# A change to a kernel

A Trainium2 kernel in raw Bass. Each change is traced through the code before it is run; then its result is given, and at the end why.

## The inputs

From the reference program:

~~~python
kernel_name = 'mk_vit_tower_d1_tok_img768_r4_e5d518'
~~~

The reference program's inputs, by name, type and shape:

~~~text
x: float32 [16, 2, 128, 128]
L0_tok_proj_w: float32 [192, 512]
L0_tok_proj_b: float32 [192]
L0_tok_pos_emb: float32 [1, 64, 192]
L0_attn_in_proj_w: float32 [768, 192]
L0_attn_conv_w: float32 [384, 1, 4]
L0_attn_conv_b: float32 [384]
L0_attn_x_proj_w: float32 [80, 384]
L0_attn_dt_proj_w: float32 [384, 48]
L0_attn_dt_proj_b: float32 [384]
L0_attn_A_log: float32 [384, 16]
L0_attn_D: float32 [384]
L0_attn_out_proj_w: float32 [192, 384]
L0_attn_alpha: float32 [384]
L0_attn_feature_gating: float32 [384]
L0_ffn_gate_w: float32 [8, 192]
L0_ffn_w1: float32 [8, 512, 192]
L0_ffn_w2: float32 [8, 192, 512]
L0_ffn_w3: float32 [8, 512, 192]
L0_ffn_ws1: float32 [512, 192]
L0_ffn_ws2: float32 [192, 512]
L0_ffn_ws3: float32 [512, 192]
~~~

## The kernel

This version passes the check below. Parts that the changes do not touch are left out, as marked.

~~~python
import numpy as np
import concourse.bass as bass
import concourse.mybir as mybir
from concourse.alu_op_type import AluOpType as ALU
from contextlib import ExitStack
F32 = mybir.dt.float32
F32R = mybir.dt.float32r
I32 = mybir.dt.int32
U32 = mybir.dt.uint32
ACT = mybir.ActivationFunctionType
AX = mybir.AxisListType
B, C_IN, IMG, PATCH = 16, 2, 128, 16
S = (IMG // PATCH) ** 2
D = 192
DA, DB = 128, D - 128
# ... lines 16 to 18 left out
TT = T // 128
G = 2
# ... lines 21 to 23 left out
I = 384
# ... lines 25 to 43 left out
SLOT_TILES = (2 * T + E * 127) // 128
TILES = TT + SLOT_TILES
# ... lines 46 to 50 left out
def program(nc, xT_d, projT_d, projb_d, pos_d, inT_d, par_d, xpT_d, dtT_d, outT_d, gateT_d, w13T_d, w2T_d, out_d):
    ctx = ExitStack()
    with ctx:
# ... lines 54 to 143 left out
        ones = sb("ones", [128, 128])
        before = sb("before", [128, 128])
# ... lines 146 to 193 left out
        ps = ctx.enter_context(nc.psum_tensor("ps", [128, 8, 512], F32))
# ... lines 195 to 203 left out
        low_ok = sem("low_ok")
# ... lines 205 to 208 left out
        consts_ok = sem("consts_ok")
# ... lines 210 to 215 left out
        tail_x = [sem(f"tail_x{p}") for p in range(2)]
        xn_tr = sem("xn_tr")
# ... lines 218 to 261 left out
        op_mm = sem("op_mm")
        h1_ok = sem("h1_ok")
        zero_ok = sem("zero_ok")
        zero_st = sem("zero_st")
        ids_ok = sem("ids_ok")
        lg_mm = sem("lg_mm")
        lg_ok = sem("lg_ok")
        top_ok = sem("top_ok")
        lmax_ok = sem("lmax_ok")
        lexp_ok = sem("lexp_ok")
        mcum_ok = sem("mcum_ok")
        rank_mm = sem("rank_mm")
        pos_ok = sem("pos_ok")
        te_ok = sem("te_ok")
        scat_st = sem("scat_st")
        xs_ld = [sem(f"xs_ld{r}") for r in range(2)]
        xs_tr = sem("xs_tr")
        x_high_ok = sem("x_high_ok")
        x_low_ok = sem("x_low_ok")
        up_a = sem("up_a")
        up_c = sem("up_c")
        sa_ok = sem("sa_ok")
        hm_ok = sem("hm_ok")
        hm_tr = sem("hm_tr")
        hT_ok = sem("hT_ok")
        down_mm = sem("down_mm")
        ysb_ok = sem("ysb_ok")
        y_st = sem("y_st")
        info_ld = sem("info_ld")
        slots_ok = sem("slots_ok")
        token_ok = sem("token_ok")
        add_start = sem("add_start")
        spare_st = sem("spare_st")
        sum_st = sem("sum_st")
        def pair_bank(p):
            return ps[:, 2 * p + 1, 0:2 * D].rearrange("p (q d) -> p q d", q=2)
        def with_output_bank(t):
            return ps[:, FBANK if t % 2 else 5, 0:D] if t < TPG else pair_bank((t - TPG) // 2)[:, t % 2, :]
        ORDER = [(0, 0), (0, 1), (0, 2), (1, 0), (1, 1), (1, 2), (0, 3), (0, 4), (0, 5), (1, 3), (1, 4), (1, 5)]
        PROJ_BANK = [4, 5, 6, 7, 4, 5, 6, 5, 7, 4, 7, 4]
        YBANK, FBANK = 6, 7
        def of_unit(n):
            return n // (IC * SLICES), n // SLICES % IC, n % SLICES
        def unit_banks(n):
            return ps[:, 2 * (n % 2):2 * (n % 2) + 2, :]
        def summed_banks(z):
            return ps[:, 4 + z % 2, :]
        def stack_banks(z):
            return (5, 6) if z == 0 else (FBANK, 4 + z % 2)
        def half_stacked(z, half):
            return stacked[:, z % 2, :, 2 * half:2 * half + 2, :].rearrange("p j a c -> p j (a c)")
        def u_bank(z):
            return FBANK if z else 1
        def b_bank(g):
            return YBANK if g else 4
        def step_bank(g, i):
            return YBANK if g and i == 1 or i == 2 and not g else FBANK if g else 1 + i
        def yT(z):
            return xnT[:, z % 2, GT * (z // IC):GT * (z // IC + 1)]
        rows_v = rows_d.rearrange("(s p) d -> s p d", p=128)
# ... lines 322 to 335 stand in the diff
            if half == 0:
                act.activation(w13[:, e, 0, :], w13_raw[e][:, 0, :], ACT.Copy).then_inc(high_ok, 1)
                return
            slot = (ENDS.index(v) + 1) % STAGED
            if ENDS.index(v) >= STAGED:
                act.wait_ge(low_ok, ENDS[ENDS.index(v) - STAGED] + 1)
            act.activation(ends_high[DB:, slot, :], w13_raw[e][DB:, 1, :], ACT.Copy)
            act.activation(w13[0:DB, e, 2, :], w13_raw[e][0:DB, 1, :], ACT.Copy).then_inc(high_ok, 1)
        def low_part(eng, v):
            e, half = HALVES[v]
            eng.wait_ge(high_ok, v + 1)
            wait(eng, low_ok, v)
            rows, high = (slice(DB, 128), ends_high[DB:, (ENDS.index(v) + 1) % STAGED, :].bitcast(F32)) if half else (
                slice(0, 128), w13[:, e, 0, :].bitcast(F32))
            eng.tensor_tensor(w13[rows, e, 1 + half, :], w13_raw[e][rows, half, :], high,
                              ALU.subtract).then_inc(low_ok, 1)
        def wait(eng, signal, count):
            if not isinstance(count, int) or count > 0:
                eng.wait_ge(signal, count)
        def pair_x_bank(p):
            return FBANK if p else 4
        def pair_x(p):
            return (xnT[:, :, GT + 256 * p:GT + 256 * (p + 1)],
                    ps[:, pair_x_bank(p), :].rearrange("p (k n) -> p k n", k=2))
        def early_x(s):
            return xnT[:, :, 128 * s:128 * (s + 1)]
        def first_x(k):
            return ps[:, FBANK if k else 4, 0:256].rearrange("p (r n) -> p r n", r=2)
        block = ctx.enter_context(nc.Block())
        FIRST_STEP, CONVERTED = 1, 8
        LOOP_START = TT + 5
        assert (TILES - 2 - LOOP_START) % 2 == 0
        def stage_loop(eng, parts, last, behind):
            def step(s, r, ends):
                for lag, part in parts:
                    if not ends or 0 <= s + lag < TILES:
                        part(s + lag, (r + lag) % 2)
            for s in range(FIRST_STEP, LOOP_START):
                step(s, s % 2, True)
                behind(s)
            with eng.Fori(0, (TILES - 2 - LOOP_START) // 2) as j:
                for s in range(LOOP_START, LOOP_START + 2):
                    step(j * 2 + s, s % 2, False)
            for s in range(TILES - 2, last + 1):
                step(s, s % 2, True)
        @block.sync
        def _(sp):
            xT_v = xT_d.rearrange("(k p) t -> p k t", p=128)
            for t in range(TT):
                sp.dma_start(xT[:, :, 128 * t:128 * (t + 1)], xT_v[:, :, 128 * t:128 * (t + 1)]).then_inc(ld_x[t], 16)
            def load_half(v):
                e, half = HALVES[v]
                if half == 0:
                    sp.dma_start(w13_raw[e][:, 0, :], w13T_d[e, 0:DA, :]).then_inc(raw_ld[v], 16)
                else:
                    for rows in (slice(0, DB), slice(DB, 128)):
                        sp.dma_start(w13_raw[e][rows, 1, :], w13T_d[e, DA:D, :]).then_inc(raw_ld[v], 16)
            def store_c(g):
                sp.wait_ge(ssm_ok, g + 1)
                for h in range(2):
# ... lines 396 to 407 left out
            for z in range(0, SLOT_TILES, 4):
                end = min(z + 4, SLOT_TILES)
                sp.dma_start(rows_v[z:end].rearrange("s p d -> p s d"), zeros[:, 0:end - z, :]).then_inc(zero_st, 16)
# ... lines 411 to 427 left out
            for v in range(IN_SCAN):
# ... lines 429 to 468 left out
            def store_shared(first, end):
                sp.wait_ge(ysb_ok, end)
                sp.dma_start(sum_v[first:end].rearrange("s p d -> p s d"), h0[:, first:end, :]).then_inc(y_st, 16)
# ... lines 472 to 502 left out
        def inputs_of(eng, g, i):
            eng.wait_ge(dt_ok, IC * g + i + 1)
            end = dt[g][:, i, S - 1::S]
            eng.tensor_tensor(end, end, par[:, i, P_ALPHA:P_ALPHA + 1].to_broadcast([128, GB]), ALU.mult).then_inc(end_ok, 1)
# ... lines 507 to 509 left out
        def _(pool):
# ... lines 511 to 520 left out
            pool.affine_select(out=before[:, :], in_=before[:, :], compare_op=ALU.is_gt, fill=0.0, base=0,
                               pattern=[[1, 128]], channel_multiplier=-1).then_inc(consts_ok, 1)
            pool.memset(ones[:, :], 1.0).then_inc(consts_ok, 1)
            pool.iota(iota_i[:, :], pattern=[[1, SLOT_TILES]], base=0, channel_multiplier=0).then_inc(consts_ok, 1)
# ... lines 525 to 568 left out
            for v in range(IN_SCAN, BY_POOL - 1):
                low_part(pool, v)
            pool.wait_ge(low_ok, BY_POOL - 1)
            inverse_deviation(pool, chain, G + 1)
            pool.wait_ge(xn_ok, TPG * (G + 2))
            low_part(pool, BY_POOL - 1)
            pool.wait_ge(low_ok, BY_POOL)
# ... lines 576 to 596 left out
        def transposed_to_sbuf(act, n):
            g = n % G
            act.wait_ge(xn_tr, n + 1)
            banks, end = ((2, 3), DB) if n < G else ((4, FBANK), 128)
            act.activation(xnT[:, 0, g * GT:(g + 1) * GT], ps[:, banks[0], :], ACT.Copy).then_inc(xnT_ok, 1)
            act.activation(xnT[0:end, 1, g * GT:(g + 1) * GT], ps[0:end, banks[1], :], ACT.Copy).then_inc(xnT_ok, 1)
# ... lines 603 to 605 left out
        def _(act):
# ... lines 607 to 626 left out
            def projected(n):
                g, m = ORDER[n]
                act.wait_ge(in_mm, n + 1)
                if m < IC:
                    act.activation(hp[:, g, m, :, K - 1:],
                                   ps[:, PROJ_BANK[n], :].rearrange("p (b s) -> p b s", b=GB),
                                   ACT.Copy).then_inc(hidden_ok, 1)
                else:
                    act.activation(sg[:, g, m - IC, :], ps[:, PROJ_BANK[n], :],
                                   ACT.Copy if g else ACT.Silu).then_inc(hidden_ok, 1)
            def gate_ends(g):
                act.wait_ge(hidden_ok, 4 * IC + 1 if g else 3 * IC)
                for i in range(IC):
                    end = sg[:, g, i, S - 1::S]
                    last = act.activation(end, end, ACT.Copy, scale=par[:, i, P_FG:P_FG + 1])
# ... lines 642 to 656 left out
            def u_high_part(z):
                act.wait_ge(uT_mm, z + 1)
                act.activation(u_high[:, z % IC, :], ps[:, u_bank(z), :], ACT.Copy).then_inc(u_high_ok, 1)
            def u_low_copy(z):
                act.wait_ge(u_less_mm, z - IC)
                act.wait_ge(stack_mm, 2 * z)
                act.activation(u_low[:, :], ps[:, u_bank(z), :], ACT.Copy).then_inc(u_low_ok, 1)
            def u_stacked(z, half):
# ... lines 665 to 669 left out
                for k in range(2):
                    last = act.activation(half_stacked(z, half)[:, 2 * k:2 * k + 2, :],
                                          ps[:, stack_banks(z)[k], :].rearrange("p (j m) -> p j m", j=2), ACT.Copy)
# ... lines 673 to 691 left out
            def y_transposed(z):
# ... lines 693 to 695 left out
                act.activation(yT(z), summed_banks(z), ACT.Copy).then_inc(yT_ok, 1)
# ... lines 697 to 734 left out
            decays_of(4, lambda: u_stacked(2, 1))
            act.wait_ge(zero_st, 16 * -(-SLOT_TILES // 4))
            act.wait_ge(spare_st, 16)
            act.wait_ge(stack_mm, 2 * IC)
            dt_linear(1, 0)
            dt_softplus(1, slice(0, 1))
            for i in range(1, IC):
                dt_linear(1, i)
            dt_softplus(1, slice(1, IC))
            decays_of(5)
            y_transposed(1)
            u_high_part(3)
            decays_of(6, lambda: u_stacked(3, 0))
            u_stacked(3, 1)
            u_high_part(4)
            decays_of(7, lambda: u_low_copy(4))
            y_transposed(2)
            u_stacked(4, 0)
            decays_of(8, lambda: u_stacked(4, 1))
            projected(3 * IC)
            projected(3 * IC + 1)
            def gate_and_high():
                projected(3 * IC + 2)
                u_high_part(5)
            decays_of(9, gate_and_high)
            u_low_copy(5)
            y_transposed(3)
            u_stacked(5, 0)
            decays_of(10, lambda: u_stacked(5, 1))
            decays_of(11, lambda: y_transposed(4))
            act.wait_ge(hidden_ok, 4 * IC)
            act.activation(sg[:, 1, :, :], sg[:, 1, :, :], ACT.Silu).then_inc(hidden_ok, 1)
            gate_ends(1)
            for v in range(4):
                high_part(act, v)
            def x_high(s, r):
                wait(act, up_c, s - 1)
                if isinstance(s, int) and s < TT:
                    source = early_x(s)
                else:
                    act.wait_ge(xs_tr, s + (1 - TT))
                    source = ps[:, 4, 0:256].rearrange("p (k n) -> p k n", k=2)
                act.activation(xs_high[:, r, :, :], source, ACT.Copy).then_inc(x_high_ok, 1)
            def silu(s, r):
                act.wait_ge(up_a, s + 1)
                wait(act, hm_ok, s - 1)
                act.activation(sa[:, r, :], ps[:, r, :], ACT.Silu).then_inc(sa_ok, 1)
            def h_copy(s, r):
                act.wait_ge(hm_tr, s + 1)
                act.activation(hT[:, r, :, :], ps[:, 5, :].rearrange("p (c n) -> p c n", c=HC),
                               ACT.Copy).then_inc(hT_ok, 1)
            def behind(s):
                for v in converted_at(s):
                    high_part(act, v)
            y_transposed(G * IC - 1)
            act.wait_ge(xn_tr, G + 1)
            for k in range(2):
                act.activation(xs_high[:, :, k, :], first_x(k), ACT.Copy).then_inc(x_high_ok, 1)
            transposed_to_sbuf(act, G)
            for v in range(4, 6):
# ... lines 795 to 803 stand in the diff
            act.wait_ge(lmax_ok, 1)
            act.activation(sc[:, :, :], lg[:, :, :], ACT.Exp).then_inc(lexp_ok, 1)
            h_copy(0, 0)
            silu(1, 1)
            act.wait_ge(tail_x[1], 1)
            stage_loop(act, [(1, silu), (0, h_copy), (2, x_high)], TILES - 1, behind)
        @block.vector
        def _(dve):
            link = [0]
            def chain(ins):
                link[0] += 1
                ins.then_inc(dve_c, 1)
                dve.wait_ge(dve_c, link[0])
            def statistics(t, added):
                dve.wait_ge(added, t + 1)
                dve.bn_stats(stats[:, t, :], h0[:, t, :])
            def moments(g, added):
                tiles = range(TPG * g, TPG * (g + 1))
                dve.wait_ge(added, TPG * (g + 1))
                chain(dve.bn_stats(stats[:, tiles[-1], :], h0[:, tiles[-1], :]))
                for t in tiles:
                    last = dve.bn_aggr(mv[:, t, :], stats[:, t, :])
                last.then_inc(aggr_ok, 1)
            def summed_rows(g, add, added, last_norm=None):
                tiles = range(TPG * g, TPG * (g + 1))
                for t in tiles:
                    add(t)
                    if t > tiles[0]:
                        statistics(t - 1, added)
                    if last_norm and t == tiles[last_norm[1]]:
                        normed(last_norm[0])
                moments(g, added)
            def normed(n):
                dve.wait_ge(rstd_ok, n + 1)
                for t in range(TPG * (n % G), TPG * (n % G) + TPG):
                    dve.tensor_scalar(xn[:, t, 0:D], h0[:, t, :], mv[:, t, 0:1], rstd[:, t:t + 1],
                                      ALU.subtract, ALU.mult).then_inc(xn_ok, 1)
                    if n >= G and t % 2:
                        dve.wait_ge(xn_ok, TPG * n + t % TPG + 1)
                        dve.tensor_copy(xn[:, t - 1:t + 1, D:2 * DA], xn[:, t - 1:t + 1, DA:D]).then_inc(ends_ok, 1)
            dve.memset(hp[:, :, :, :, 0:K - 1].rearrange("p g i b s -> p (g i b) s"), 0.0).then_inc(pads_ok, 1)
            dve.wait_ge(ld_pos, 48)
            chain(dve.tensor_tensor(posb[:, :], posb[:, :], projb[:, :], ALU.add))
            dve.memset(decays[:, :, :, :, :, 0].rearrange("p r a b n -> p (r a b n)"), 0.0).then_inc(starts_ok, 1)
            def embedded(t):
                dve.wait_ge(patch_mm, t + 1)
                dve.tensor_tensor(h0[:, t, :], ps[:, t % 2, 0:D], posb[:, :], ALU.add).then_inc(h0_ok, 1)
            summed_rows(0, embedded, h0_ok)
            dve.wait_ge(consts_ok, 3)
            chain(dve.tensor_copy(iota[:, :], iota_i[:, :]))
            normed(0)
            summed_rows(1, embedded, h0_ok)
            normed(1)
            dve.tensor_scalar(steps[:, :], iota[:, 0:TT], 128.0, None, ALU.mult)
            dve.memset(msum[:, :, 0:1], 0.0)
            dve.tensor_scalar(same_expert[:, :, :], iota[:, 0:TT + 1].unsqueeze(1).to_broadcast([128, E, TT + 1]),
                              0.0, None, ALU.is_gt)
            dve.wait_ge(ld_par, 48)
            def scan_coefficients(g):
                dve.wait_ge(xp_mm, g + 1)
# ... lines 864 to 910 left out
            dve.wait_ge(xn_tr, G)
# ... lines 912 to 1063 left out
            def tile_counts():
# ... lines 1065 to 1072 left out
                chain(dve.tensor_tensor_scan(tend[:, :], ones[:, 0:E], ntile[:, :], 0.0, ALU.mult, ALU.add))
# ... lines 1074 to 1081 left out
                chain(dve.tensor_reduce(posf[:, :, :], hot[:, :, :, :], AX.X, ALU.add))
                dve.tensor_copy(pos_i[:, :, :], posf[:, :, :]).then_inc(pos_ok, 1)
            def tile_experts():
                chain(dve.tensor_tensor(tcmp[:, :, :], iota[:, :].unsqueeze(2).to_broadcast([128, SLOT_TILES, E]),
                                        tend[:, :].unsqueeze(1).to_broadcast([128, SLOT_TILES, E]), ALU.is_ge))
                chain(dve.tensor_reduce(tef[:, :], tcmp[:, :, :], AX.X, ALU.add))
                chain(dve.tensor_scalar(tef[:, :], tef[:, :], float(E - 1), None, ALU.min))
                dve.tensor_copy(te[:, :], tef[:, :]).then_inc(te_ok, 1)
            def slot_weights():
                dve.wait_ge(info_ld, 16)
                dve.tensor_copy(token[:, :], info[:, :, TOKEN - 2 * DA])
                for k, same in enumerate((ALU.is_equal, ALU.not_equal)):
                    last = dve.tensor_tensor(chosen[:, k, :], info[:, :, FIRST_EXPERT - 2 * DA], tef[:, :], same)
                chain(last)
                for k in range(2):
                    last = dve.tensor_tensor(chosen[:, k, :], chosen[:, k, :], info[:, :, WEIGHT + k - 2 * DA],
                                             ALU.mult)
                chain(last)
                dve.tensor_tensor(weight[:, :], chosen[:, 0, :], chosen[:, 1, :], ALU.add).then_inc(slots_ok, 1)
                dve.wait_ge(slots_ok, 1)
            def x_low(s, r):
                dve.wait_ge(x_high_ok, s + 1)
                if isinstance(s, int) and s < TT:
                    source = early_x(s)
                else:
                    source = ps[:, 4, 0:256].rearrange("p (k n) -> p k n", k=2)
                dve.tensor_tensor(xs_low[:, r, :, :], source, xs_high[:, r, :, :].bitcast(F32),
                                  ALU.subtract).then_inc(x_low_ok, 1)
            def gated(s, r):
                dve.wait_ge(up_c, s + 1)
                dve.wait_ge(sa_ok, s + 1)
                dve.tensor_tensor(hm[:, r, :], ps[:, 2 + r, :], sa[:, r, :], ALU.mult).then_inc(hm_ok, 1)
            def result(s, r):
                dve.wait_ge(down_mm, s + 1)
                if isinstance(s, int) and s < TT:
                    dve.tensor_tensor(h0[:, s, :], ps[:, 6 + r, 0:D], h0[:, s, :], ALU.add).then_inc(ysb_ok, 1)
                    return
                if not isinstance(s, int) or s >= TT + 2:
                    dve.wait_ge(sum_st, s * 16 + -16 * (TT + 1))
                n = slice(s - TT, s - TT + 1) if isinstance(s, int) else bass.ds(s + -TT, 1)
                dve.tensor_tensor(ysb[:, r, :], ps[:, 6 + r, 0:D], weight[:, n].to_broadcast([128, D]),
                                  ALU.mult).then_inc(ysb_ok, 1)
            def behind(s):
                if s == 1:
                    tile_experts()
                if s == TT - 1:
                    slot_weights()
                for v in low_at(s):
                    low_part(dve, v)
            gated_sum(G * IC - 2)
            normed(G)
            for v in range(IN_SCAN):
                low_part(dve, v)
            gated_sum(G * IC - 1)
            dve.wait_ge(cs_ok, UNITS - 1)
            dve.wait_ge(xnT_ok, 2 * (G + 1))
            dve.wait_ge(x_high_ok, 2)
            for k in range(2):
                dve.tensor_tensor(xs_low[:, :, k, :], first_x(k), xs_high[:, :, k, :].bitcast(F32),
                                  ALU.subtract).then_inc(x_low_ok, 1)
# ... lines 1142 to 1155 stand in the diff
            shifted_logits()
            one_hots()
            token_weights()
# ... lines 1159 to 1164 stand in the diff
        @block.tensor
        def _(pe):
            def transposes(n):
                g = n % G
                banks, end = ((2, 3), DB) if n < G else ((4, FBANK), 128)
                if n == 1:
                    pe.wait_ge(xnT_ok, 2)
                if n == G:
                    pe.wait_ge(yT_ok, G * IC - 1)
                    pe.wait_ge(h1_ok, TPG)
                for q in range(TPG):
                    pe.wait_ge(xn_ok, TPG * n + q + 1)
                    pe.transpose(ps[:, banks[0], 128 * q:128 * (q + 1)], xn[:, TPG * g + q, 0:DA], ident[:, :])
                if n >= G:
                    pe.wait_ge(ends_ok, 2)
                for q in range(TPG):
                    last = pe.transpose(ps[0:end, banks[1], 128 * q:128 * (q + 1)],
                                        xn[:, TPG * g + q, DA:DA + end], ident[:, :])
                last.then_inc(xn_tr, 1)
            def last_transposes(p):
                out = ps[:, pair_x_bank(p), :].rearrange("p (k q n) -> p k q n", k=2, q=2)
                for q in range(2):
                    t = TPG + 2 * p + q
                    pe.wait_ge(xn_ok, G * TPG + t + 1)
                    pe.transpose(out[:, 0, q, :], xn[:, t, 0:DA], ident[:, :])
                pe.wait_ge(ends_ok, p + 3)
                for q in range(2):
# ... lines 1192 to 1197 stand in the diff
                if t >= 2:
                    pe.wait_ge(h0_ok, t - 1)
                for k in range(PK):
                    last = pe.matmul(ps[:, t % 2, 0:D], xT[:, k, 128 * t:128 * (t + 1)], projT[:, k, :],
                                     start=(k == 0), stop=(k == PK - 1))
                last.then_inc(patch_mm, 1)
                if t == TPG + 1:
                    pe.wait_ge(ident_ok, 2)
                    transposes(0)
            PROJ_FREE = {4: 1, 5: 2, 7: 3}
            def project_first(n):
                g, m = ORDER[n]
                if n in PROJ_FREE:
                    pe.wait_ge(hidden_ok, PROJ_FREE[n])
                if n == 2 * IC:
                    pe.wait_ge(dt_lin, IC)
                if n == 2 * IC + 1:
                    pe.wait_ge(stacked_ok, 4)
                if n == 3 * IC:
                    pe.wait_ge(stacked_ok, 10)
                if n == 3 * IC + 2:
                    pe.wait_ge(hidden_ok, 3 * IC + 1)
                pe.matmul(ps[:, PROJ_BANK[n], :], inTa[:, 128 * m:128 * (m + 1)], xnT[:, 0, GT * g:GT * (g + 1)],
                          start=True, stop=False)
            def project_second(n):
                g, m = ORDER[n]
                pe.matmul(ps[:, PROJ_BANK[n], :], inTb[:, 128 * m:128 * (m + 1)], xnT[0:DB, 1, GT * g:GT * (g + 1)],
                          start=False, stop=True).then_inc(in_mm, 1)
            def project(n):
                project_first(n)
                project_second(n)
            def coefficients(g, i):
                if g and i == 0:
                    pe.wait_ge(hidden_ok, 2 * IC + 1)
                pe.wait_ge(h_ok, IC * g + i + 1)
                last = pe.matmul(ps[0:XP, YBANK if g else 0, :], xpT[:, i, :], hid[g][:, i, :],
                                 start=(i == 0), stop=(i == IC - 1))
                if i == IC - 1:
                    last.then_inc(xp_mm, 1)
            def b_transposes(g):
                pe.wait_ge(ssm_ok, g + 1)
                rows = slice(ROW_B, ROW_B + N)
                for q in range(TPG):
                    last = pe.transpose(ps[:, YBANK if g else 0, N * q:N * (q + 1)], ssm[rows, g, 128 * q:128 * (q + 1)],
                                        ident[rows, rows])
                last.then_inc(bt_mm, 1)
            def b_copies(g):
                pe.wait_ge(b_parts_ok, g + 1)
                pe.wait_ge(copies_ok, 10)
                if g:
                    pe.wait_ge(dt_lin, IC + 2)
                else:
                    pe.wait_ge(hidden_ok, 2 * IC)
                width = TPG * N
                for j in range(BLOCKS):
                    for part in range(2):
                        last = pe.matmul(ps[:, b_bank(g), width * j:width * (j + 1)],
                                         spread_b[:, j, BLOCK * (1 - part):BLOCK * (1 - part) + 128],
                                         b_parts[:, part, :], start=(part == 0), stop=(part == 1), skip_group_check=True)
# ... lines 1257 to 1263 left out
                        pe.wait_ge(dt_lin, IC + 1)
                elif i == 2:
                    pe.wait_ge(stacked_ok, 2)
                else:
                    pe.wait_ge(ssm_ok, 1)
                pe.matmul(ps[:, step_bank(g, i), :], dtT[:, 128 * i:128 * (i + 1)], ssm[0:R, g, :],
                          start=True, stop=True).then_inc(dt_mm, 1)
            def u_transposes(z):
                pe.wait_ge(u_ok, z + 1)
                if z == IC:
                    pe.wait_ge(dt_lin, IC * G)
                elif z == G * IC - 1:
                    pe.wait_ge(hidden_ok, 3 * IC + 2)
                elif z == 2:
                    pe.wait_ge(hidden_ok, 3 * IC)
                elif z:
                    pe.wait_ge(stacked_ok, 2 * z)
                for q in range(TPG):
                    last = pe.matmul(ps[:, u_bank(z), 128 * q:128 * (q + 1)], u[:, z % IC, 128 * q:128 * (q + 1)],
                                     ident[:, :], start=(q == 0), stop=True, is_transpose=True,
                                     skip_group_check=True)
                last.then_inc(uT_mm, 1)
            def u_less_high(z):
                pe.wait_ge(u_high_ok, z + 1)
                pe.wait_ge(diag_ok, 1)
                pe.matmul(ps[:, u_bank(z), :], minus[:, :], u_high[:, z % IC, :], start=False, stop=True,
                          skip_group_check=True).then_inc(u_less_mm, 1)
            def u_copies(z, half):
                if half:
                    pe.wait_ge(stacked_ok, 2 * z + 1)
                else:
                    pe.wait_ge(u_high_ok, z + 1)
                    pe.wait_ge(u_low_ok, z + 1)
                    if z == 0:
                        pe.wait_ge(hidden_ok, 2 * IC)
                    elif z == 1:
                        pe.wait_ge(stacked_ok, 2)
                    else:
                        pe.wait_ge(yT_ok, z - 1)
                tokens = slice(256 * half, 256 * (half + 1))
                for j in range(BLOCKS):
                    o = ps[:, stack_banks(z)[j // 2], 256 * (j % 2):256 * (j % 2 + 1)]
                    pe.matmul(o, spread_u[:, j, 2 * BLOCK:], u_high[:, z % IC, tokens], start=True, stop=False,
                              skip_group_check=True)
                    last = pe.matmul(o, spread_u[:, j, 0:128], u_low[:, tokens], start=False, stop=True,
                                     skip_group_check=True)
                last.then_inc(stack_mm, 1)
            pe.wait_ge(xnT_ok, 2)
            pe.wait_ge(ld_par, 48)
            for n in range(IC):
                project(n)
            transposes(1)
            pe.wait_ge(xnT_ok, 2 * G)
            for n in range(IC, 2 * IC):
                project(n)
            pe.wait_ge(ld_mid, 80)
            pe.wait_ge(h0_ok, TT)
            for i in range(IC):
                coefficients(0, i)
            time_step_product(0, 0)
# ... lines 1324 to 1331 stand in the diff
                    pe.wait_ge(scan_ok, n - 1)
                if s in (0, 2):
                    pe.wait_ge(stacked_ok, 2 * (IC * g + i) + 1 + s // 2)
                if i == 0:
                    if g:
                        pe.wait_ge(diag_dve, len(BUILT_BY_DVE) + s + 1)
                    elif s in BUILT_BY_POOL:
                        pe.wait_ge(diag_pool, BUILT_BY_POOL.index(s) + 1)
                    else:
                        pe.wait_ge(diag_dve, BUILT_BY_DVE.index(s) + 1)
                for j in range(BLOCKS):
                    for q in range(2):
                        rows = slice(64 * q, 64 * (q + 1))
                        last = pe.matmul(
                            unit_banks(n)[:, q, :].rearrange("p (n j t) -> p j n t", n=NH, j=BLOCKS)[:, j, :, :],
                            stacked[rows, (IC * g + i) % 2, j, s % TPG, :],
                            diagB[rows, s, j, :, :].rearrange("p n t -> p (n t)"),
                            start=True, stop=True, skip_group_check=True)
                last.then_inc(dbu_mm, 1)
            def summed(n):
                z, s = n // SLICES, n % SLICES
                pe.wait_ge(cs_ok, n + 1)
                if s == 0:
                    if z >= 2:
                        pe.wait_ge(yT_ok, z - 1)
                    elif z == 0:
                        pe.wait_ge(diag_dve, len(BUILT_BY_DVE))
                    if z == G * IC - 2:
                        pe.wait_ge(hidden_ok, 4 * IC)
                    if z == G * IC - 1:
                        pe.wait_ge(h1_ok, TPG - 1)
                t = s % TPG
                for c in range(NH):
                    last = pe.matmul(summed_banks(z)[:, 128 * t:128 * (t + 1)],
                                     states[:, n % SLOTS, 128 * c:128 * (c + 1)], ident[:, :],
                                     start=(s == 0 and c == 0), stop=True, is_transpose=True,
                                     skip_group_check=True)
                last.then_inc(nsum_mm, 1)
            def sum_bank_free(z):
                if z:
                    pe.wait_ge(y_ok, z)
                else:
                    pe.wait_ge(b_parts_ok, G)
                if z == 1:
                    pe.wait_ge(diag_dve, len(BUILT_BY_DVE) + SLICES)
            def time_order(z):
                pe.wait_ge(yT_ok, z + 1)
                for q in range(TPG):
                    last = pe.matmul(ps[:, YBANK, 128 * q:128 * (q + 1)], yT(z)[:, 128 * q:128 * (q + 1)], ident[:, :],
                                     start=(q == 0), stop=True, is_transpose=True, skip_group_check=True)
                last.then_inc(ysum_mm, 1)
            def output(t):
                if t == 0:
                    pe.wait_ge(y_ok, IC)
                    pe.wait_ge(stacked_ok, 2 * G * IC)
                    pe.wait_ge(yT_ok, IC + 1)
                if t >= 2:
                    pe.wait_ge(h1_ok, t - 1)
                for i in range(IC):
                    last = pe.matmul(with_output_bank(t), sg[:, 0, i, 128 * t:128 * (t + 1)], outT[:, i, :],
                                     start=(i == 0), stop=(i == IC - 1))
                last.then_inc(op_mm, 1)
            def pair_output(p, chunks):
                pe.wait_ge(y_ok, IC + chunks[-1] + 1)
                pe.wait_ge(scan_ok, UNITS - 1 + p)
                for q in range(2):
                    t = 2 * p + q
                    for i in chunks:
                        last = pe.matmul(with_output_bank(TPG + t), sg[:, 1, i, 128 * t:128 * (t + 1)], outT[:, i, :],
                                         start=(q == 0 and i == 0), stop=True, skip_group_check=True)
# ... lines 1402 to 1423 left out
                    project_second(2 * IC + (5, 7, 8).index(n))
                if n in (9, 10, 11):
                    coefficients(1, n - 9)
                if n == 12:
                    b_transposes(1)
                if n in (14, 27, 31, 40, 47):
                    sum_bank_free((14, 27, 31, 40, 47).index(n))
                    time_order((14, 27, 31, 40, 47).index(n))
                if n in (15, 16, 17):
                    time_step_product(1, n - 15)
                if n == 18:
                    b_copies(1)
                if n in (30, 32, 33):
                    project_first(3 * IC + (30, 32, 33).index(n))
                if n in (31, 33, 34):
                    project_second(3 * IC + (31, 33, 34).index(n))
                if n in (39, 40, 41, 42):
                    output(n - 39)
            def logits(g):
                if g == 0:
                    pe.wait_ge(xnT_ok, 2 * (G + 1))
                    pe.wait_ge(x_low_ok, 2)
                    pe.wait_ge(yT_ok, G * IC)
                for t in range(TPG * g, TPG * (g + 1)):
                    if g and t % 2 == 0:
                        pe.wait_ge(tail_x[(t - TPG) // 2], 1)
                    o = ps[:, 5 - g, (t - TPG * g) * E:(t - TPG * g + 1) * E]
                    pe.matmul(o, xnT[:, 0, 128 * t:128 * (t + 1)], gateTa[:, :], start=True, stop=False)
                    last = pe.matmul(o, xnT[0:DB, 1, 128 * t:128 * (t + 1)], gateTb[:, :], start=False, stop=True)
                last.then_inc(lg_mm, 1)
            def x_transposes(s, r):
                if isinstance(s, int) and s < TT:
                    return
                pe.wait_ge(xs_ld[r], s * 8 + (16 - 8 * r - 8 * TT))
                pe.wait_ge(x_low_ok, s)
                pe.transpose(ps[:, 4, 0:128], xs[:, r, 0:DA], ident[:, :])
                pe.transpose(ps[:, 4, 128:256], xs[:, r, DA:], ident[:, :]).then_inc(xs_tr, 1)
            def expert(weights, s):
                if isinstance(s, int) and s < TT:
                    return weights[:, 0]
                n = slice(s - TT, s - TT + 1) if isinstance(s, int) else bass.ds(s + -TT, 1)
                return weights[:, 1:E + 1][:, pe.value_load(te[0:1, n], min_val=0, max_val=E - 1)]
            def up_half(s, r, we, c):
                high, low = xs_high[:, r, :, :], xs_low[:, r, :, :]
                o = ps[:, 2 * c + r, :]
                wh, wl, ends = (we[:, k, c * HID:(c + 1) * HID] for k in range(3))
                pe.matmul(o, high[:, 0, :], wh, start=True, stop=False)
                pe.matmul(o, high[:, 0, :], wl, start=False, stop=False)
                pe.matmul(o, low[:, 0, :], wh, start=False, stop=False)
                pe.matmul(o, low[:, 0, :], wl, start=False, stop=False)
                pe.matmul(o, high[:, 1, :], ends, start=False, stop=False)
                return pe.matmul(o, low[:, 1, :], ends, start=False, stop=True)
            def up_first(s, r, we):
                pe.wait_ge(x_low_ok, s + 1)
                wait(pe, hm_ok, s - 1)
                up_half(s, r, we, 0).then_inc(up_a, 1)
            def up_second(s, r, we):
                up_half(s, r, we, 1).then_inc(up_c, 1)
            def up_around(s, r):
# ... lines 1483 to 1491 stand in the diff
                for c in range(HC):
                    last = pe.transpose(ps[:, 5, 128 * c:128 * (c + 1)], hm[:, r, 128 * c:128 * (c + 1)], ident[:, :])
                last.then_inc(hm_tr, 1)
            def down(s, r):
                we = expert(w2, s)
                pe.wait_ge(hT_ok, s + 1)
                wait(pe, ysb_ok, s - 1)
                for c in range(HC):
                    last = pe.matmul(ps[:, 6 + r, 0:D], hT[:, r, c, :], we[:, c * D:(c + 1) * D],
                                     start=(c == 0), stop=(c == HC - 1))
                last.then_inc(down_mm, 1)
            def ranks():
                pe.wait_ge(mcum_ok, 1)
                pe.wait_ge(consts_ok, 3)
                o = ps[:, 4, 0:E * (TT + 1)]
                pe.matmul(o, ones[:, :], mcum[:, :, :].rearrange("p e t -> p (e t)"), start=True, stop=True)
                pe.matmul(o.rearrange("p (e t) -> p e t", e=E)[:, :, 0:TT], before[:, :], msum[:, :, 1:],
                          start=False, stop=True, skip_group_check=True).then_inc(rank_mm, 1)
            def behind(s):
                if s == TT - 2:
                    pe.wait_ge(te_ok, 1)
                    pe.wait_ge(ld_w2, 16 * E)
                    pe.wait_ge(low_ok, len(HALVES))
            shared = w13[:, 0]
            summed(UNITS - 3)
            summed(UNITS - 2)
            pair_output(0, range(IC - 1))
            summed(UNITS - 1)
            transposes(G)
            sum_bank_free(G * IC - 1)
            time_order(G * IC - 1)
            pair_output(1, range(IC - 1))
            for p in range(2):
                pair_output(p, range(IC - 1, IC))
            pe.wait_ge(ld_w2s, 16)
            pe.wait_ge(low_ok, IN_SCAN)
            pe.wait_ge(x_low_ok, 2)
            up_first(0, 0, shared)
            up_second(0, 0, shared)
            logits(0)
            for p in range(2):
                last_transposes(p)
            logits(1)
            pe.wait_ge(h1_ok, TPG + 2)
            up_first(1, 1, shared)
            pe.wait_ge(lg_ok, 1)
            h_transposes(0, 0)
            ranks()
            up_second(1, 1, shared)
            down(0, 0)
            stage_loop(pe, [(1, up_around), (0, down)], TILES - 2, behind)
            h_transposes(TILES - 1, (TILES - 1) % 2)
            down(TILES - 1, (TILES - 1) % 2)
_ARRAYS = ("xT", "projT", "projb", "pos", "inT", "params", "xpT", "dtT", "outT", "gateT", "w13T", "w2T")
def kernel(x, L0_tok_proj_w, L0_tok_proj_b, L0_tok_pos_emb, L0_attn_in_proj_w, L0_attn_conv_w, L0_attn_conv_b,
           L0_attn_x_proj_w, L0_attn_dt_proj_w, L0_attn_dt_proj_b, L0_attn_A_log, L0_attn_D, L0_attn_out_proj_w,
           L0_attn_alpha, L0_attn_feature_gating, L0_ffn_gate_w, L0_ffn_w1, L0_ffn_w2, L0_ffn_w3,
           L0_ffn_ws1, L0_ffn_ws2, L0_ffn_ws3):
    import concourse.bacc as bacc
# ... lines 1551 to 1582 left out
~~~

## The check

Each version is built for the chip and then run in the instruction-level simulator with its race detector on. The run must end, and the outputs must be finite and agree with the reference within bounds. A version can fail by a data race, a semaphore race, a deadlock, NaN or inf, wrong values, a read of memory that it has not written, or a refusal by the build. The simulator fills memory that was never written with NaN and refuses most reads of bytes that still belong to an earlier tile.

## Change 1, to the kernel above

~~~diff
--- before.py
+++ after.py
@@ -322,14 +322,16 @@
         sum_v = out_d.rearrange("(s p) d -> s p d", p=128)
         HALVES = [(0, 0), (0, 1), (1, 0), (1, 1), (2, 0), (2, 1), (5, 0), (5, 1), (3, 1), (3, 0), (4, 0), (4, 1),
                   (6, 0), (6, 1), (7, 0), (7, 1), (8, 0), (8, 1)]
-        IN_SCAN, BY_POOL = 2, 5
+        IN_SCAN, BY_POOL, LAST_CONVERTED = 2, 5, 5
         ENDS = [v for v in range(len(HALVES)) if HALVES[v][1]]
         def converted_at(s):
             first = CONVERTED + 2 * (s - FIRST_STEP)
             return range(first, min(first + 2, len(HALVES)))
         def low_at(s):
             first = BY_POOL + 2 + 2 * (s - FIRST_STEP)
-            return range(first, min(first + 2, len(HALVES)))
+            if s > LAST_CONVERTED:
+                return range(0)
+            return range(first, len(HALVES) if s == LAST_CONVERTED else first + 2)
         def high_part(act, v):
             e, half = HALVES[v]
             act.wait_ge(raw_ld[v], 16 * (1 + half))
@@ -795,9 +797,10 @@
                 high_part(act, v)
             silu(0, 0)
             x_high(2, 0)
-            act.wait_ge(xn_tr, G + 2)
-            out, x = pair_x(0)
-            act.activation(out, x, ACT.Copy).then_inc(tail_x[0], 1)
+            for p in range(2):
+                act.wait_ge(xn_tr, G + 2 + p)
+                out, x = pair_x(p)
+                act.activation(out, x, ACT.Copy).then_inc(tail_x[p], 1)
             for v in range(6, 8):
                 high_part(act, v)
             act.preload_act_table_set("natural_log_exp_and_others")
@@ -1142,14 +1145,10 @@
             second_rows()
             normed(G + 1)
             gated(0, 0)
-            x_low(2, 0)
-            dve.wait_ge(xn_tr, G + 3)
-            out, x = pair_x(1)
-            dve.tensor_copy(out, x).then_inc(tail_x[1], 1)
             read_logits(0)
             largest(0)
             largest_at(0)
-            low_part(dve, BY_POOL)
+            x_low(2, 0)
             read_logits(1)
             largest(1)
             largest_at(1)
@@ -1159,6 +1158,7 @@
             tile_counts()
             slots()
             gated(1, 1)
+            low_part(dve, BY_POOL)
             low_part(dve, BY_POOL + 1)
             result(0, 0)
             stage_loop(dve, [(2, x_low), (1, gated), (0, result)], TILES - 1, behind)
@@ -1192,6 +1192,12 @@
                     t = TPG + 2 * p + q
                     last = pe.transpose(out[:, 1, q, :], xn[:, t, DA:2 * DA], ident[:, :])
                 last.then_inc(xn_tr, 1)
+            def kept_busy(bank, count):
+                for _ in range(count):
+                    pe.matmul(ps[:, bank, 0:128], ones[:, :], ones[:, :], start=True, stop=True,
+                              skip_group_check=True)
+            pe.wait_ge(consts_ok, 3)
+            kept_busy(FBANK, 8)
             pe.wait_ge(ld_proj, 16)
             for t in range(TT):
                 pe.wait_ge(ld_x[t], 16)
@@ -1324,8 +1330,11 @@
             b_transposes(0)
             time_step_product(0, 1)
             b_copies(0)
+            kept_busy(3, 8)
             u_transposes(0)
+            kept_busy(3, 4)
             u_copies(0, 0)
+            kept_busy(3, 4)
             def inputs(n):
                 g, i, s = of_unit(n)
                 if n >= 2:
@@ -1483,9 +1492,12 @@
                 we = expert(w13, s)
                 up_first(s, r, we)
                 h_transposes(s - 1, 1 - r)
-                if not isinstance(s, int) or s + 1 < TILES:
+                first_routed = isinstance(s, int) and s + 1 == TT
+                if not first_routed and (not isinstance(s, int) or s + 1 < TILES):
                     x_transposes(s + 1, 1 - r)
                 up_second(s, r, we)
+                if first_routed:
+                    x_transposes(s + 1, 1 - r)
             def h_transposes(s, r):
                 pe.wait_ge(hm_ok, s + 1)
                 wait(pe, hT_ok, s)
~~~

### Trace

1. The diff in order:
   - `LAST_CONVERTED = 5` and a new `low_at`: which DVE steps do the low parts (`low_ok`, `high_ok`, `ends_high`, `w13`).
   - ACT copies both token pairs: banks 4 and FBANK (7) into `xnT`, with `tail_x[0]` and `tail_x[1]`.
   - DVE loses `wait_ge(xn_tr, G + 3)` and the pair 1 copy. `x_low(2, 0)` moves behind `largest_at(0)`.
   - `low_part(dve, BY_POOL)` moves behind `gated(1, 1)`.
   - PE gains `kept_busy`: 8 matmuls into bank 7 at the start, then 8, 4 and 4 into bank 3.
   - `up_around` issues the first routed `x_transposes` after `up_second`.

2. Constants. T = 16·64 = 1024, so TT = 8 and TPG = 4. SLOT_TILES = 3064 // 128 = 23, so TILES = 31 and LOOP_START = 13. HALVES has 18 entries. ENDS = [1, 3, 5, 7, 8, 11, 13, 15, 17].

3. `low_at` by hand. s=1 gives 7, 8; s=2 gives 9, 10; s=3 gives 11, 12; s=4 gives 13, 14. s=5 gives range(15, 18), and s≥6 gives nothing. With 0..4 done early and 5, 6 done before the loop, each of 0..17 occurs once. PE's `wait_ge(low_ok, len(HALVES))` at s=6 still reaches 18.

4. Does low part 17 at s=5 block DVE for good? It needs `high_ok` 18. ACT's `converted_at(5)` is 16, 17, so ACT reaches 18 in its own `behind(5)`. That needs step 5 of ACT: `silu(6)`, `h_copy(5)`, `x_high(7)`, whose inputs come from DVE's step 5 or earlier. ACT's wait for 17's staging slot is at most `low_ok` 16, which DVE gives before it stops at 17. Had DVE gone on to step 6, `x_low(8)` would need `x_high_ok` 9 from ACT's step 6, behind the same conversions. No cycle arises.

5. Does the later `low_part(dve, 5)` starve ACT? ACT runs `high_part` 6 and 7 before `silu(1, 1)`, and DVE's `gated(1, 1)` needs that silu. `high_part(7)` has ENDS index 3 and waits for `ENDS[3 - STAGED] + 1`. STAGED's value is left out. At 1 this would be `low_ok` 6 and a deadlock, but the slot formula `% STAGED` would then be a constant, so the rotation implies at least 2. At 2 the wait is `low_ok` 4, given by the pool. The slot of 5 is then rewritten by v=8, which waits `low_ok` 6 in ACT's `behind(1)`. DVE gives that after `gated(1, 1)`, which needs only earlier ACT work. Whether an SP load waits on `low_ok` is in left-out lines; the printed ones show none.

6. The ACT pair copies. `xn_tr` counts: transposes 0, 1, G give 3; `last_transposes(0)` gives 4 and `(1)` gives 5. `wait_ge(xn_tr, G + 2 + p)` asks 4, then 5. PE's second `last_transposes` waits `xn_ok` 15, 16 and `ends_ok` 4, all from DVE's `normed(G + 1)`, which precedes `gated(0, 0)`. It waits on nothing from ACT's tail copies, so ACT's second wait ends.

7. Bank 7 around the moved copy. Before it, PE's `logits(0)` waited `xnT_ok` 6, so ACT's earlier FBANK read is over. After it, PE's next FBANK write is `down(1, 1)`, behind `logits(1)`, which waits `tail_x[1]` at t=6. Bank 4 is rewritten by `logits(1)` only after `tail_x[0]`. The target `xnT[:, :, 768:1024]` last held `yT`, read by PE's `time_order(G * IC - 1)`, issued before the transposes that raise `xn_tr`; the Trainium skill's TensorE page says matmuls start and complete in program order.

8. Readers of that new ACT data. PE's logits wait `tail_x`. ACT itself waits `tail_x[1]` before the loop, so `x_high(6)` reads finished bytes. DVE's `x_low(6)` waits `x_high_ok` 7, raised after that wait. The DVE write it used to rely on is therefore replaced by an ordered one.

9. What went with the removed DVE wait? `read_logits(1)` follows PE's `logits(1)`, which is itself behind `last_transposes`. Between, DVE handles group 0 logits in bank 5, which PE next writes in `h_transposes(0, 0)` behind `lg_ok`. The bodies of `read_logits` and `largest` are left out. `x_low(2, 0)` touches no PSUM; it waits `x_high_ok` 3, raised by ACT before its tail copies. ACT's `x_high(2, 0)` waited `up_c` 1, so overwriting `xs_low[:, 0]` follows PE's last read of tile 0. Its increment remains the third on `x_low_ok`, before PE's `up_first(2)` asks 3.

10. `kept_busy` operands. `ones` is [128, 128], memset by the pool. The three printed `consts_ok` increments are `before`, `ones` and iota, so 3 means all of them. `ranks` still uses `ones` as a matmul operand near the end, so its bytes stay. The output is 128 fp32 columns, within one bank. No printed pool line before them waits on PE; lines 511-520 are left out.

11. `kept_busy(FBANK, 8)`: bank 7 has no earlier user, and its next writer is `PROJ_BANK[3]` on PE with start=True.

12. `kept_busy(3, ...)`: is bank 3 open to another engine? `transposes(1)` wrote it and ACT read it with `xnT_ok` to 4; PE has waited `xnT_ok` 2·G = 4. Group 0 uses banks 1, 2, 6 for `step_bank`, 4 for `b_bank`, 0 for coefficients and b transposes, 1 for `u_bank(0)`, and 5, 6 for `stack_banks(0)`. Bank 3 returns with `unit_banks(1)`, after all three calls. The PSUM page confines a start's clear to its own bank, so bank 1 keeps its bits.

13. `up_around` at s=7: `first_routed` is true, so `x_transposes(8, 0)` runs once, after `up_second`. It waits `xs_ld[0]` 64+16−64 = 16 and `x_low_ok` 8, from DVE's step 5. ACT's `x_high(8)` waits `up_c` 7 and `xs_tr` 1, both reached. At s=8 the old order holds; at s=30 neither branch runs. In the rolled loop `isinstance` is false, so the routed branch is the old one.

14. Weighing. No printed line yields a race, cycle or stale read. The riskiest access is ACT's bank 7 read for pair 1, closed before PE's reuse by `pe.wait_ge(tail_x[(t - TPG) // 2], 1)`. What remains is the unseen STAGED and any hidden `low_ok` wait. The forecast is a pass.

Verdict before the run: it passes the check (chance of passing: 86 in 100).

### Result

The version passed the check. It also gave the right result on a Trainium2 chip.

## Why change 1 passed

A near version failed with a data race:

~~~text
RaceCondition: Single-core race (core 0)
READ(w13_raw8_85) without proper synchronization with prior op WRITE(w13_76) which is DVE instruction #285, but this READ is only synchronized with DVE instructions through #284.
Prior Instruction I-1750 : DVE TensorTensor wait:S[low_ok]>=17 out=[dt.float32r@w13_76_set+1796096:[[27648, 64], [1, 1024]]] in=[dt.float32@w13_raw8_85_set+132096:[[2048, 64], [1, 1024]], dt.float32@ends_high_56_set+196608:[[3072, 64], [1, 1024]]] op=AluOpType.subtract  update:S[low_ok]++1
[cut]
~~~

From that version to this one:

~~~diff
--- before.py
+++ after.py
@@ -330,6 +330,7 @@
         def low_at(s):
             first = BY_POOL + 2 + 2 * (s - FIRST_STEP)
-            end = len(HALVES) if s >= LAST_CONVERTED else first + 2
-            return range(first, end)
+            if s > LAST_CONVERTED:
+                return range(0)
+            return range(first, len(HALVES) if s == LAST_CONVERTED else first + 2)
         def high_part(act, v):
             e, half = HALVES[v]
~~~

The change most easily breaks in `low_at`, where the last DVE low parts are pulled into step 5. In the passing version step 5 gives `range(15, 18)`, and `if s > LAST_CONVERTED:` with `return range(0)` makes step 6 empty. Each half, 0 to 17, is subtracted once.

The near version had `end = len(HALVES) if s >= LAST_CONVERTED else first + 2`. At s=6, `first` is 7 + 2·5 = 17, so `range(17, 18)` ran half 17 a second time. The message fits. I-1750, DVE #285, is half 17: it waits `low_ok` 17 and writes expert 8, plane 2 of `w13` (26 × 1024 into a 27648-element row). The repeat again waits only `low_ok` 17, which half 16 (likely #284) satisfies, so #285 is not covered. The reader is cut, but the read operand `w13_raw8_85` makes the repeated low part the likely one. That requires `w13_raw[8]` to share bytes with `w13`, an allocation not printed.

The rule is the message's: the read must be synchronized with the prior write. The Trainium skill's VectorE page says that AWS's compiler likewise treats a same-engine read-after-write as needing a semaphore. Without the repeat there is no second read.

The trace in hindsight. The forecast was right. Step 3 decided it: with "s≥6 gives nothing" and each half occurring once, it closes the very repeat on which the near version failed. 

Step 5 rested on left-out `STAGED` and inferred "at least 2". The message's `ends_high` row of 3072 elements, 1024 per slot, gives 3. Then `high_part(7)` waits `low_ok` 2, and the slot of 5 is rewritten by v=11 with a wait for 6, so the doubt closes the same way. Step 9 left the bodies of `read_logits` and `largest` unseen, and step 10 left pool lines unseen. The pass settles those doubts and any hidden `low_ok` wait. Step 14 named the bank 7 read as riskiest; the near version broke in the low parts.

To carry over. When a change makes one loop step absorb the remaining items of a schedule, list the items of the next steps too: a start that still lags the end repeats work, and a repeat that waits on its own old count is not ordered after the first pass.
